# A change to a kernel

A Trainium2 kernel in raw Bass. Each change is traced through the code before it is run; then its result is given, and at the end why.

## The inputs

From the reference program:

~~~python
kernel_name = 'mk_adj_preln_d4_adj_r2_98d958'
~~~

The reference program's inputs, by name, type and shape:

~~~text
x: float32 [5120, 64]
adj: float32 [5120, 5120]
L0_gnn_W_u: float32 [64, 64]
L0_gnn_diag_u: float32 [2048]
L0_gnn_par_u: float32 [2]
L0_gnn_W_i: float32 [64, 64]
L0_gnn_diag_i: float32 [3072]
L0_gnn_par_i: float32 [2]
L0_gnn_ln_gamma: float32 [64]
L0_gnn_ln_beta: float32 [64]
L2_gnn_weights: float32 [4, 64, 64]
L2_gnn_bias: float32 [64]
L3_gnn_W: float32 [64, 64]
L3_gnn_b: float32 [64]
~~~

## The kernel

This version passes the check below. Parts that the changes do not touch are left out, as marked.

~~~python
import concourse.bass as bass
from concourse import mybir
from contextlib import ExitStack
import numpy as np
F32 = mybir.dt.float32
F32R = mybir.dt.float32r
ALU = mybir.AluOpType
ACT = mybir.ActivationFunctionType
AX = mybir.AxisListType
P = 128
N = 5120
D = 64
U = 2048
B = 512
SUB = B // P
NB = N // B
NT = N // P
HALVES = 2
HS = SUB // HALVES
PASSES = 5
SLOTS = 4
LAG = 2
OWN_BANKS = 3
EPS = 1e-5
RD = SUB * D
class Chain:
    def __init__(self, eng, sem):
        self.eng, self.sem, self.n = eng, sem, 0
    def step(self, ins):
        ins.then_inc(self.sem, 1)
        self.n += 1
        self.eng.wait_ge(self.sem, self.n)
WEIGH = [(5,), (3,), (3,), (3, 7), ()]
MAKE = [(4,), (), (2,), (2, 7, 9), ()]
SPLIT = [5, 3, 3, 10, None]
# ... lines 36 to 109 left out
        for i, row in enumerate(self.dual_rows):
# ... lines 111 to 113 left out
    def used_no(self, n):
        return self.dual_no.get(n, self.own_no[n])
    def rows_at(self, step, delay, *passes):
        return [r for r in self.ended.get(step - delay, []) if self.rows[r][0] in passes]
    def turns_at(self, step, delay=0):
        return [(r, j) for r, (p, m) in enumerate(self.rows) for j, d in enumerate(WEIGH[p])
                if self.end_step[p, m] + d == step - delay]
def gnn_stack(nc, x_d, adj_d, wu_d, du_d, pu_d, wi_d, di_d, pi_d, gam_d, bet_d, w2_d, b2_d, w3_d, b3_d, out_d):
    plan = Plan()
    ctx = ExitStack()
    with ctx:
        def sb(name, shape, dt=F32, stack=ctx):
            return stack.enter_context(nc.sbuf_tensor(name, shape, dt))
        def sem(name):
            return ctx.enter_context(nc.semaphore(name))
        adj_t = nc.dram_tensor("adj_t", (NB, NB, P, SUB, B), F32, kind="Internal").ap()
# ... lines 130 to 132 left out
        X = sb("X", [P, NT, D])
        E = sb("E", [P, NT, D])
        R = sb("R", [P, NT, D])
# ... lines 136 to 140 left out
        total = sb("total", [P, NT])
        rstd = sb("rstd", [P, NT])
        minus_half = sb("minus_half", [P, NT])
        gam = sb("gam", [P, D])
        bet = sb("bet", [P, D])
        b2 = sb("b2", [P, D])
        b3 = sb("b3", [P, D])
        w_in = sb("w_in", [D, 2, D])
        w2 = sb("w2", [D, 4, D])
        w3 = sb("w3", [D, D])
        ident = sb("ident", [P, P])
        fold = sb("fold", [P, D])
        with ExitStack() as early:
            raw = sb("raw", [P, NB, SUB, B], F32, early)
            h_acc = sb("h_acc", [P, NB, B], F32, early)
            S = sb("S", [P, NT, D], F32, early)
            ego_t = [sb(f"ego_t{i}", [D, B], F32, early) for i in range(2)]
            sq_early = [sb(f"sq_early{i}", [P, SUB, D], F32, early) for i in range(2)]
        whole += [sb(f"whole{s}", [P, SUB, B]) for s in range(2, SLOTS)]
        high += [sb(f"high{s}", [P, SUB, B], F32R) for s in range(2, SLOTS)]
        low += [sb(f"low{s}", [P, SUB, B], F32R) for s in range(2, SLOTS)]
        part = sb("part", [P, NB, B])
        y_sb = [sb(f"y_sb{i}", [P, B]) for i in range(2)]
        feat_t = [sb(f"feat_t{i}", [D, B]) for i in range(2)]
        cen = [sb(f"cen{i}", [P, SUB, D]) for i in range(2)]
        sq = [sb(f"sq{i}", [P, SUB, D]) for i in range(2)]
        feats = [None, sb("feats1", [P, NT, 2 * D], F32R)]
        feats[0] = sb("feats0", [P, NT, 2 * D], F32R)
        out_rows = sq
        turned = [ctx.enter_context(nc.psum_tensor(f"turned{h}", [P, HS, B], F32)) for h in range(HALVES)]
        acc = [ctx.enter_context(nc.psum_tensor(f"acc{i}", [P, B], F32)) for i in range(2)]
        aux = [ctx.enter_context(nc.psum_tensor(f"aux{i}", [P, B], F32)) for i in range(2)]
        own_bank = [acc[0][:, :], acc[1][:, :], turned[0][:, 0, :]]
        dual_bank = [turned[1][:, 0, :], turned[1][:, 1, :]]
        weighed = turned[0][:, 1, 0:RD].rearrange("p (a d) -> p a d", d=D)
        aux_rows = [a[:, 0:RD].rearrange("p (a d) -> p a d", d=D) for a in aux]
# ... lines 177 to 180 left out
        late_in = sem("late_in")
        x_in = sem("x_in")
        made = sem("made")
# ... lines 184 to 189 left out
        h_added = sem("h_added")
# ... lines 191 to 195 left out
        centred = sem("centred")
        squared = sem("squared")
        var_ready = sem("var_ready")
        pow_ready = sem("pow_ready")
# ... lines 200 to 203 left out
        e_ready = sem("e_ready")
        h_rows = sem("h_rows")
# ... lines 206 to 211 left out
        rows_ready = sem("rows_ready")
        upper_ready = sem("upper_ready")
        feats_ready = sem("feats_ready")
        feat_turned = sem("feat_turned")
        feat_copied = sem("feat_copied")
        feat_mult = sem("feat_mult")
        mult_read = sem("mult_read")
        deg_ready = sem("deg_ready")
        dis_ready = sem("dis_ready")
        out_ready = sem("out_ready")
        out_stored = [sem(f"out_stored{i}") for i in range(2)]
        act_step = sem("act_step")
        dve_step = sem("dve_step")
        pool_step = sem("pool_step")
# ... lines 226 to 229 left out
        WEIGHTS = [(w2[:, 0, :],), (w2[:, 1, :],), (w2[:, 2, :],), (w2[:, 3, :], w3[:, :]), ()]
        SOURCE = [(E,), (R,), (E,), (R, R), ()]
        MADE = [E, R, E, E]
        LN_START = [("start", m) for m in range(NB)]
        LN_H = [x for i in range(NB + 2) for x in ((("h", i),) if i < NB else ()) + ((("x", i - 2),) if i >= 2 else ())]
        LN_PASS = [(p, m) for p, m in plan.rows if p in (0, 3)]
        LN_NO = {x: i for i, x in enumerate(LN_START + LN_H + LN_PASS)}
        def features_made(r, j):
            return NB + plan.made_no[r, j]
        def of(m):
            return slice(m * SUB, (m + 1) * SUB)
        row_shape = [P, SUB, D]
        ego_turning = turned[0][0:D, 0, :]
        ego_product = turned[1][:, 0, 0:RD].rearrange("p (a d) -> p a d", d=D)
        t_t = ego_t[0]
        def over_features(v):
            return v.unsqueeze(2).broadcast_to(row_shape)
        def over_nodes(v):
            return v[:, :].unsqueeze(1).broadcast_to(row_shape)
        N_STEPS = plan.steps
        DUAL_NO = {row: i for i, row in enumerate(plan.dual_rows)}
        TOTAL_TILES = NB * NB
        block = ctx.enter_context(nc.Block())
        @block.sync
        def _(sp):
            sp.dma_start(X[:, :, :], x_v).then_inc(x_in, 16)
            for dst, src in ((diag[:, 0:U // P], du_d.rearrange("(t p) -> p t", p=P)),
                             (diag[:, U // P:NT], di_d.rearrange("(t p) -> p t", p=P)),
                             (par[:, 0:2], pu_d.partition_broadcast(P)), (par[:, 2:4], pi_d.partition_broadcast(P)),
                             (w_in[:, 0, :], wu_d), (w_in[:, 1, :], wi_d)):
                sp.dma_start(dst, src, allow_slow_non_contiguous=True).then_inc(early_in, 16)
            for m in range(NB):
                sp.dma_start(raw[:, m], adj_v[:, m, :, 0, :]).then_inc(raw_in[m], 16)
            def store(g, m):
                sp.wait_ge(half_copied, g * (NB * 2) + (2 * m + 2))
                src = whole[m % 2][:, :, :].rearrange("p a n -> p (a n)")
                dst = adj_t_v[:, m, g] if isinstance(g, int) else \
                    adj_t_v[:, m, bass.ds(g, 1), :].rearrange("p g n -> p (g n)")
                sp.dma_start(dst, src).then_inc(stored[m % 2], 16)
            def load_next(g, m):
                sp.wait_ge(half_turned, g * (NB * 2) + (2 * m + 2))
                src = adj_v[:, m, :, g + 1, :] if isinstance(g, int) else \
                    adj_v[:, m, :, bass.ds(g + 1, 1), :].rearrange("p a g k -> p a (g k)")
                sp.dma_start(raw[:, m], src).then_inc(raw_in[m], 16)
            def group(g):
                for m in range(NB):
                    load_next(g, m)
                    store(g, m)
            group(0)
            with sp.Fori(1, NB - 1) as g:
                group(g)
            for m in range(NB):
                store(NB - 1, m)
            for s in range(2):
                sp.wait_ge(stored[s], 16 * TOTAL_TILES // 2)
            for n, (p, m, k, dual) in enumerate(plan.tiles):
                if n >= SLOTS:
                    sp.wait_ge(low_ready, TOTAL_TILES + n - SLOTS + 1)
                elif n < 2:
                    sp.wait_ge(low_ready, TOTAL_TILES)
                sp.dma_start(whole[n % SLOTS][:, :, :].rearrange("p a n -> p (a n)"), adj_t_v[:, m, k]) \
                    .then_inc(whole_in[n % SLOTS], 16)
        @block.tensor
        def _(pe):
            def multiply(v, slot, bank, start, stop):
                for i in range(SUB):
                    for piece in (high, low):
                        last = nc.tensor.matmul(bank, v[:, i, :], piece[slot][:, i, :],
                                                start=start and i == 0 and piece is high,
                                                stop=stop and i == SUB - 1 and piece is low)
                return last
            def products_for_t(g, m):
                pe.wait_ge(raw_in[m], g * 16 + 16)
                for a in range(SUB):
                    last = nc.tensor.matmul(aux[0][0:D, :], E[:, m * SUB + a, :], raw[:, m, a, :],
                                            start=(m == 0 and a == 0), stop=(m == NB - 1 and a == SUB - 1))
                if m == NB - 1:
                    last.then_inc(t_done, 1)
            pe.wait_ge(made, 3)
            for m in range(NB + 2):
                if m < NB:
                    pe.wait_ge(ego_ready, m + 1)
                    if m >= 1:
                        pe.wait_ge(ego_copied, m)
                    for a in range(SUB):
                        last = nc.tensor.transpose(ego_turning[:, a * P:(a + 1) * P], S[:, m * SUB + a, :], ident[:, :])
                    last.then_inc(ego_turned, 1)
                if 1 <= m <= NB:
                    r = m - 1
# ... lines 319 to 321 left out
                    if r >= 1:
                        pe.wait_ge(e_ready, r)
                    for a in range(SUB):
                        last = nc.tensor.matmul(ego_product[:, a, :], ego_t[r % 2][:, a * P:(a + 1) * P],
                                                w_in[:, 0 if r * B < U else 1, :], start=True, stop=True)
                    last.then_inc(ego_mult, 1)
                if m >= 2:
                    pe.wait_ge(e_ready, m - 1)
                    products_for_t(0, m - 2)
            def turn_half(g, m, h):
                if not (isinstance(g, int) and g * NB + m == 0):
                    pe.wait_ge(half_copied, g * (NB * 2) + (2 * m + h - 1))
                for b in range(HS):
                    for a in range(SUB):
                        last = nc.tensor.transpose(turned[h][:, b, a * P:(a + 1) * P],
                                                   raw[:, m % NB, a, (h * HS + b) * P:(h * HS + b + 1) * P], ident[:, :])
                last.then_inc(half_turned, 1)
            def turn_t(g):
                pe.wait_ge(t_copied, g + 1)
                for b in range(SUB):
                    last = nc.tensor.matmul(aux[1][:, b * D:(b + 1) * D], t_t[:, b * P:(b + 1) * P], ident[0:D, 0:D],
                                            start=True, stop=True)
                last.then_inc(t_turned, 1)
            def group(g, followed=True):
                first = isinstance(g, int) and g == 0
                for m in range(NB):
                    if m + 1 < NB or followed:
                        pe.wait_ge(deg_summed, g * NB + (m + 2))
                        turn_half(g, m + 1, 0)
                        if m == 0:
                            turn_t(g)
                        turn_half(g, m + 1, 1)
                    if m == 0:
                        pe.wait_ge(t_ready, g + 1)
                    pe.wait_ge(low_ready, g * NB + (m + 1))
                    if not (first and m < 2):
                        pe.wait_ge(h_added, g * NB + (m - 1))
                    multiply(t_cur, m % 2, acc[m % 2][:, :], True, True).then_inc(used, 1)
                    if followed:
                        products_for_t(g + 1, m)
            pe.wait_ge(e_ready, NB)
            pe.wait_ge(deg_summed, 1)
            for h in range(HALVES):
                turn_half(0, 0, h)
            group(0)
            with pe.Fori(1, NB - 1) as g:
                group(g)
            group(NB - 1, followed=False)
            pe.wait_ge(h_added, TOTAL_TILES)
            for m in range(NB):
                if m >= 2:
                    pe.wait_ge(centred, LN_NO["h", m - 2] + 1)
                for a in range(SUB):
                    last = nc.tensor.matmul(aux[m % 2][:, a * D:(a + 1) * D], h_acc[:, m, a * P:(a + 1) * P], fold[:, :],
                                            start=True, stop=True)
                last.then_inc(h_rows, 1)
            pe.wait_ge(centred, LN_NO["h", NB - 1] + 1)
            def aux_read(pe, r):
                p = plan.rows[r][0]
                if p == 0:
                    pe.wait_ge(y_read, r + 1)
                elif p == 1:
                    pe.wait_ge(feats_ready, NB + r + 1)
                elif p in (2, 3):
                    pe.wait_ge(rows_ready, features_made(r, 0))
                else:
                    pe.wait_ge(y_read, r - 3 * NB + 1)
            for s in range(N_STEPS):
                n = plan.step_tile[s]
                if n is not None:
                    p, m, k, dual = plan.tiles[n]
                    pe.wait_ge(low_ready, TOTAL_TILES + n + 1)
                    pe.wait_ge(feats_ready, k + 1 if p == 0 else NB + plan.row_no[p - 1, k] + 1)
                    first, last_one = plan.first_own[p, m] == n, plan.last_own[p, m] == n
                    number = NB * p + (m if p % 2 == 0 else NB - 1 - m)
# ... lines 397 to 400 left out
                for r in plan.rows_at(s, 1, *range(PASSES)):
# ... lines 402 to 404 left out
                    for a in range(SUB):
                        last = nc.tensor.matmul(aux[0][:, a * D:(a + 1) * D], y_sb[r % 2][:, a * P:(a + 1) * P],
                                                fold[:, :], start=True, stop=True)
                    last.then_inc(y_rows, 1)
                for r, j in plan.turns_at(s):
                    q, (p, m) = plan.weigh_no[r, j], plan.rows[r]
# ... lines 411 to 419 left out
                for r, j in plan.turns_at(s, 1):
# ... lines 421 to 424 left out
                    for a in range(SUB):
                        last = nc.tensor.matmul(weighed[:, a, :], feat_t[q % 2][:, a * P:(a + 1) * P], WEIGHTS[p][j],
                                                start=True, stop=True)
                    last.then_inc(feat_mult, 1)
                for n in plan.duals_in.get(s, []):
                    p, m, k, _ = plan.tiles[n]
                    row = (p + 1, m)
                    i = DUAL_NO[row]
                    pe.wait_ge(feats_ready, NB + plan.row_no[p, k] + 1)
                    first, last_one = plan.first_dual[row] == n, plan.last_dual[row] == n
                    if first and i >= 2:
                        pe.wait_ge(part_saved, i - 1)
                    multiply(feats[(p + 1) % 2][:, of(k)], n % SLOTS, dual_bank[i % 2], first, last_one) \
                        .then_inc(multiplied, 1)
        @block.scalar
        def _(act):
            chain = Chain(act, act_step)
            def square(row, v, out):
                act.wait_ge(centred, LN_NO[row] + 1)
                nc.scalar.activation(out, v, ACT.Square).then_inc(squared, 1)
            def copy_ego(m):
                act.wait_ge(ego_turned, m + 1)
                if m >= 2:
                    act.wait_ge(ego_mult, m - 1)
                nc.scalar.activation(ego_t[m % 2][:, :], ego_turning, ACT.Copy).then_inc(ego_copied, 1)
            for m in range(NB + 2):
                if m < NB:
                    square(("start", m), R[:, of(m), :], sq_early[m % 2][:, :, :])
                if m >= 2:
                    copy_ego(m - 2)
            for dst, src in ((w3[:, :], w3_d), (w2[:, :, :], w2_d.rearrange("k i o -> i k o")),
                             (gam[:, :], gam_d.partition_broadcast(P)), (bet[:, :], bet_d.partition_broadcast(P)),
                             (b2[:, :], b2_d.partition_broadcast(P)), (b3[:, :], b3_d.partition_broadcast(P))):
                act.dma_start(dst, src).then_inc(late_in, 16)
            def copy_turned(g, m):
                for h in range(HALVES):
                    act.wait_ge(half_turned, g * (NB * 2) + (2 * m + h + 1))
                    if h == 0 and not (isinstance(g, int) and g * NB + m < 2):
                        act.wait_ge(stored[m % 2], g * (16 * NB // 2) + 16 * (m // 2))
                        act.wait_ge(low_ready, g * NB + (m - 1))
                    nc.scalar.activation(whole[m % 2][:, h * HS:(h + 1) * HS, :], turned[h][:, :, :],
                                         ACT.Copy).then_inc(half_copied, 1)
            def take_high(g, m):
                act.wait_ge(half_copied, g * (NB * 2) + (2 * m + 2))
                if not (isinstance(g, int) and g * NB + m < 2):
                    act.wait_ge(used, g * NB + (m - 1))
                nc.scalar.activation(high[m % 2][:, :, :], whole[m % 2][:, :, :], ACT.Copy).then_inc(high_ready, 1)
            def copy_t(g):
                act.wait_ge(t_done, g + 1)
                if not isinstance(g, int) or g > 0:
                    act.wait_ge(t_turned, g)
                nc.scalar.activation(t_t[:, :], aux[0][0:D, :], ACT.Copy).then_inc(t_copied, 1)
            def take_t_high(g):
                act.wait_ge(t_turned, g + 1)
                if not isinstance(g, int) or g > 0:
                    act.wait_ge(used, g * NB)
                nc.scalar.activation(t_cur[:, :, 0:D], aux_rows[1], ACT.Copy).then_inc(t_high, 1)
            def group(g, followed=True):
                take_t_high(g)
                for m in range(1, NB + 1 if followed else NB):
                    copy_turned(g, m)
                    take_high(g, m)
                if followed:
                    copy_t(g + 1)
            copy_t(0)
            copy_turned(0, 0)
            take_high(0, 0)
            group(0)
            with act.Fori(1, NB - 1) as g:
                group(g)
            group(NB - 1, followed=False)
            for i in range(NB + 5):
                if i < NB:
                    square(("h", i), E[:, of(i), :], sq[i % 2][:, :, :])
                if 0 <= i - 2 < NB:
                    square(("x", i - 2), E[:, of(i - 2), :], cen[i % 2][:, :, :])
                if 0 <= i - 4 < NB:
                    act.wait_ge(rows_ready, i - 4 + 1)
                    nc.scalar.activation(feats[0][:, of(i - 4), 0:D], R[:, of(i - 4), :], ACT.Copy).then_inc(upper_ready, 1)
            for s in range(N_STEPS):
                n = plan.step_tile[s]
                if n is not None:
                    slot = n % SLOTS
                    act.wait_ge(whole_in[slot], 16 * (n // SLOTS + 1))
                    if n >= SLOTS:
                        act.wait_ge(multiplied, plan.used_no(n - SLOTS))
                    nc.scalar.activation(high[slot][:, :, :], whole[slot][:, :, :], ACT.Copy).then_inc(high_ready, 1)
                for i in plan.part_saved_in.get(s, []):
                    p, m = plan.dual_rows[i]
                    act.wait_ge(multiplied, plan.dual_no[plan.last_dual[p, m]])
                    act.wait_ge(y_saved, plan.row_no[p - 1, m] + 1)
                    nc.scalar.activation(part[:, m, :], dual_bank[i % 2], ACT.Copy).then_inc(part_saved, 1)
                for r in plan.rows_at(s, 3, 1):
                    p, m = plan.rows[r]
                    act.wait_ge(y_rows, r + 1)
                    nc.scalar.activation(R[:, of(m), :], aux_rows[0], ACT.Copy).then_inc(y_copied, 1)
                    nc.scalar.activation(feats[0][:, of(m), 0:D], aux_rows[0], ACT.Copy).then_inc(upper_ready, 1)
                for r in plan.rows_at(s, 3, 0) + plan.rows_at(s, 6, 3):
                    square(plan.rows[r], cen[r % 2][:, :, :], sq[r % 2][:, :, :])
                for r in plan.rows_at(s, 5, 0) + plan.rows_at(s, 3, 2) + plan.rows_at(s, 10, 3):
                    p, m = plan.rows[r]
                    act.wait_ge(rows_ready, features_made(r, len(MAKE[p]) - 1))
                    nc.scalar.activation(feats[(p + 1) % 2][:, of(m), 0:D], MADE[p][:, of(m), :], ACT.Copy).then_inc(upper_ready, 1)
                for r, j in plan.turns_at(s, 2):
                    q = plan.weigh_no[r, j]
                    act.wait_ge(feat_turned, q + 1)
                    if q >= 2:
                        act.wait_ge(feat_mult, q - 1)
                    nc.scalar.activation(feat_t[q % 2][:, :], aux[1][0:D, :], ACT.Copy).then_inc(feat_copied, 1)
                for r in plan.rows_at(s, 4, 4):
# ... lines 535 to 541 left out
        def _(dve):
            chain = Chain(dve, dve_step)
            stt = nc.vector.scalar_tensor_tensor
            def centre(row, v, m, out):
                chain.step(nc.vector.tensor_reduce(total[:, of(m)], v, AX.X, ALU.add))
                stt(out, over_features(total[:, of(m)]), -1.0 / D, v, ALU.mult, ALU.add).then_inc(centred, 1)
            def variance(row, squares, m):
                dve.wait_ge(squared, LN_NO[row] + 1)
                chain.step(nc.vector.tensor_reduce(rstd[:, of(m)], squares, AX.X, ALU.add))
                nc.vector.tensor_scalar(rstd[:, of(m)], rstd[:, of(m)], 1.0 / D, EPS, ALU.mult, ALU.add).then_inc(var_ready, 1)
            def relu_norm(row, c, m, out):
                dve.wait_ge(pow_ready, LN_NO[row] + 1)
                return stt(out, c, 0.0, over_features(rstd[:, of(m)]), ALU.max, ALU.mult)
            def sum_rows(g, m):
                dve.wait_ge(raw_in[m], g * 16 + 16)
                out = deg_part[:, of(m), g] if isinstance(g, int) else \
                    deg_part[:, of(m), bass.ds(g, 1)].rearrange("p a g -> p (a g)")
                nc.vector.tensor_reduce(out, raw[:, m], AX.X, ALU.add).then_inc(deg_summed, 1)
            dve.wait_ge(x_in, 16)
            for i in range(NB + 4):
                if i < NB:
                    centre(("start", i), X[:, of(i), :], i, R[:, of(i), :])
                if 0 <= i - 1 < NB:
                    variance(("start", i - 1), sq_early[(i - 1) % 2][:, :, :], i - 1)
                if 0 <= i - 2 < NB:
                    m = i - 2
                    chain.step(relu_norm(("start", m), R[:, of(m), :], m, R[:, of(m), :]))
                    if m == 0:
                        dve.wait_ge(early_in, 16 * 6)
                        chain.step(nc.vector.tensor_tensor(par[:, 0:1], par[:, 0:1], par[:, 1:2], ALU.mult))
                        chain.step(nc.vector.tensor_tensor(par[:, 2:3], par[:, 2:3], par[:, 3:4], ALU.mult))
                    nc.vector.tensor_tensor(S[:, of(m), :], R[:, of(m), :], over_features(diag[:, of(m)]),
                                            ALU.mult).then_inc(ego_ready, 1)
                if 0 <= i - 4 < NB:
                    m = i - 4
                    dve.wait_ge(ego_mult, m + 1)
                    stt(E[:, of(m), :], ego_product, par[:, 0:1] if m * B < U else par[:, 2:3], R[:, of(m), :],
                        ALU.mult, ALU.add).then_inc(e_ready, 1)
                    if m < NB - 1:
                        sum_rows(0, m)
            def take_t_rest(g):
                dve.wait_ge(t_high, g + 1)
                nc.vector.tensor_tensor(t_cur[:, :, D:2 * D], aux_rows[1], t_cur[:, :, 0:D].bitcast(F32),
                                        ALU.subtract).then_inc(t_ready, 1)
            def take_low(g, m):
                dve.wait_ge(high_ready, g * NB + (m + 1))
                nc.vector.tensor_tensor(low[m % 2][:, :, :], whole[m % 2][:, :, :],
                                        high[m % 2][:, :, :].bitcast(F32), ALU.subtract).then_inc(low_ready, 1)
            def add_h(g, m):
                dve.wait_ge(used, g * NB + (m + 1))
                if isinstance(g, int) and g == 0:
                    ins = nc.vector.tensor_copy(h_acc[:, m, :], acc[m % 2][:, :])
                else:
                    ins = nc.vector.tensor_tensor(h_acc[:, m, :], acc[m % 2][:, :], h_acc[:, m, :], ALU.add)
                ins.then_inc(h_added, 1)
            def group(g, followed=True):
                take_t_rest(g)
                for m in range(NB):
                    if m + 1 < NB or followed:
                        take_low(g, m + 1)
                    if m == 0 and not (isinstance(g, int) and g == 0):
                        dve.wait_ge(h_added, g * NB)
                    add_h(g, m)
                    if m == 0:
                        sum_rows(g, NB - 1)
                    elif followed:
                        sum_rows(g + 1, m - 1)
            take_low(0, 0)
            group(0)
            with dve.Fori(1, NB - 1) as g:
                group(g)
            group(NB - 1, followed=False)
            dve.wait_ge(late_in, 16 * 6)
            dve.wait_ge(deg_summed, TOTAL_TILES)
            nc.vector.tensor_reduce(dis[:, :], deg_part[:, :, :], AX.X, ALU.add).then_inc(deg_ready, 1)
            for i in range(NB + 5):
                if i < NB:
                    dve.wait_ge(h_rows, i + 1)
                    chain.step(nc.vector.tensor_reduce(total[:, of(i)], aux_rows[i % 2], AX.X, ALU.add))
                    stt(E[:, of(i), :], over_features(total[:, of(i)]), -1.0 / D, aux_rows[i % 2],
                        ALU.mult, ALU.add).then_inc(centred, 1)
                if 0 <= i - 1 < NB:
                    variance(("h", i - 1), sq[(i - 1) % 2][:, :, :], i - 1)
                if 0 <= i - 2 < NB:
                    m = i - 2
                    dve.wait_ge(pow_ready, LN_NO["h", m] + 1)
                    e, x = E[:, of(m), :], X[:, of(m), :]
                    chain.step(nc.vector.tensor_tensor(e, e, over_features(rstd[:, of(m)]), ALU.mult))
                    chain.step(nc.vector.tensor_tensor(e, e, over_nodes(gam), ALU.mult))
                    chain.step(nc.vector.tensor_tensor(e, e, over_nodes(bet), ALU.add))
                    chain.step(nc.vector.tensor_tensor(e, e, R[:, of(m), :], ALU.add))
                    chain.step(nc.vector.tensor_tensor(x, x, e, ALU.add))
                    centre(("x", m), x, m, e)
                if 0 <= i - 3 < NB:
                    variance(("x", i - 3), cen[(i - 3) % 2][:, :, :], i - 3)
                if 0 <= i - 4 < NB:
                    m = i - 4
                    relu_norm(("x", m), E[:, of(m), :], m, R[:, of(m), :]).then_inc(rows_ready, 1)
                if 0 <= i - 5 < NB:
                    m = i - 5
                    dve.wait_ge(upper_ready, m + 1)
                    nc.vector.tensor_tensor(feats[0][:, of(m), D:2 * D], R[:, of(m), :],
                                            feats[0][:, of(m), 0:D].bitcast(F32), ALU.subtract).then_inc(feats_ready, 1)
            def take_rest(r):
                p, m = plan.rows[r]
                dve.wait_ge(upper_ready, NB + r + 1)
                nc.vector.tensor_tensor(feats[(p + 1) % 2][:, of(m), D:2 * D], MADE[p][:, of(m), :],
                                        feats[(p + 1) % 2][:, of(m), 0:D].bitcast(F32), ALU.subtract).then_inc(feats_ready, 1)
            for s in range(N_STEPS):
                n = plan.step_tile[s]
                if n is not None:
                    slot = n % SLOTS
                    dve.wait_ge(high_ready, TOTAL_TILES + n + 1)
                    nc.vector.tensor_tensor(low[slot][:, :, :], whole[slot][:, :, :], high[slot][:, :, :].bitcast(F32),
                                            ALU.subtract).then_inc(low_ready, 1)
                for r in plan.rows_at(s, 10, 3):
                    take_rest(r)
                for r in plan.rows_at(s, 9, 3):
                    p, m = plan.rows[r]
                    dve.wait_ge(feat_mult, plan.weigh_no[r, 1] + 1)
                    g = E[:, of(m), :]
                    nc.vector.tensor_tensor(g, weighed, over_nodes(b3), ALU.add).then_inc(mult_read, 1)
                    dve.wait_ge(mult_read, plan.weigh_no[r, 1] + 1)
                    dve.wait_ge(dis_ready, 1)
                    nc.vector.tensor_tensor(g, g, over_features(dis[:, of(m)]), ALU.mult).then_inc(rows_ready, 1)
                for r in plan.rows_at(s, 7, 3):
                    p, m = plan.rows[r]
                    relu_norm((p, m), cen[r % 2][:, :, :], m, R[:, of(m), :]).then_inc(rows_ready, 1)
                for r in plan.rows_at(s, 6, 3):
                    variance(plan.rows[r], sq[r % 2][:, :, :], plan.rows[r][1])
# ... lines 672 to 729 left out
        def _(pool):
            op = nc.gpsimd
            chain = Chain(pool, pool_step)
            chain.step(op.memset(minus_half[:, :], -0.5))
            chain.step(op.memset(ident[:, :], 0.0))
            chain.step(op.memset(fold[:, :], 0.0))
            op.affine_select(out=ident[:, :], in_=ident[:, :], compare_op=ALU.not_equal, fill=1.0, base=0,
                             pattern=[[-1, P]], channel_multiplier=1).then_inc(made, 1)
            op.affine_select(out=fold[:, :], in_=fold[:, :], compare_op=ALU.not_equal, fill=1.0, base=0,
                             pattern=[[-1, D]], channel_multiplier=1).then_inc(made, 1)
            pool.wait_ge(made, 2)
            op.affine_select(out=fold[:, :], in_=fold[:, :], compare_op=ALU.not_equal, fill=1.0, base=-D,
                             pattern=[[-1, D]], channel_multiplier=1).then_inc(made, 1)
            def raise_variances(rows):
                for row in rows:
                    pool.wait_ge(var_ready, LN_NO[row] + 1)
                    v = rstd[:, of(row[1])]
                    op.tensor_tensor(v, v, minus_half[:, 0:SUB], ALU.pow).then_inc(pow_ready, 1)
            raise_variances(LN_START)
            raise_variances(LN_H)
            pool.wait_ge(deg_ready, 1)
            chain.step(op.tensor_scalar(dis[:, :], dis[:, :], 1.0, None, ALU.add))
            chain.step(op.tensor_scalar(diag[:, :], dis[:, :], 0.0, None, ALU.is_equal))
            chain.step(op.tensor_tensor(dis[:, :], dis[:, :], diag[:, :], ALU.add))
            chain.step(op.tensor_tensor(dis[:, :], dis[:, :], minus_half[:, :], ALU.pow))
            chain.step(op.tensor_scalar(diag[:, :], diag[:, :], -1.0, 1.0, ALU.mult, ALU.add))
            op.tensor_tensor(dis[:, :], dis[:, :], diag[:, :], ALU.mult).then_inc(dis_ready, 1)
            raise_variances(LN_PASS)
_INS = ['x', 'adj', 'L0_gnn_W_u', 'L0_gnn_diag_u', 'L0_gnn_par_u', 'L0_gnn_W_i', 'L0_gnn_diag_i', 'L0_gnn_par_i',
        'L0_gnn_ln_gamma', 'L0_gnn_ln_beta', 'L2_gnn_weights', 'L2_gnn_bias', 'L3_gnn_W', 'L3_gnn_b']
def kernel(**inputs):
# ... lines 761 to 766 left out
    for name in _INS:
        a = _np.ascontiguousarray(inputs[name])
        arrays[f"in_{name}_dram"] = a
        args.append(nc.dram_tensor(f"in_{name}_dram", a.shape, _mybir.dt.from_np(a.dtype), kind="ExternalInput").ap())
    out = nc.dram_tensor("out_dram", (N, D), _mybir.dt.float32, kind="ExternalOutput").ap()
# ... lines 772 to 775 left out
~~~

## The check

Each version is built for the chip and then run in the instruction-level simulator with its race detector on. The run must end, and the outputs must be finite and agree with the reference within bounds. A version can fail by a data race, a semaphore race, a deadlock, NaN or inf, wrong values, a read of memory that it has not written, or a refusal by the build. The simulator fills memory that was never written with NaN and refuses most reads of bytes that still belong to an earlier tile.

## Change 1, to the kernel above

~~~diff
--- before.py
+++ after.py
@@ -150,22 +150,22 @@
         w3 = sb("w3", [D, D])
         ident = sb("ident", [P, P])
         fold = sb("fold", [P, D])
+        fold_centred = sb("fold_centred", [P, D])
+        cen = [sb(f"cen{i}", [P, SUB, D]) for i in range(2)]
+        sq = [sb(f"sq{i}", [P, SUB, D]) for i in range(2)]
         with ExitStack() as early:
             raw = sb("raw", [P, NB, SUB, B], F32, early)
             h_acc = sb("h_acc", [P, NB, B], F32, early)
             S = sb("S", [P, NT, D], F32, early)
             ego_t = [sb(f"ego_t{i}", [D, B], F32, early) for i in range(2)]
-            sq_early = [sb(f"sq_early{i}", [P, SUB, D], F32, early) for i in range(2)]
+        feats = [sb("feats0", [P, NT, 2 * D], F32R)]
         whole += [sb(f"whole{s}", [P, SUB, B]) for s in range(2, SLOTS)]
         high += [sb(f"high{s}", [P, SUB, B], F32R) for s in range(2, SLOTS)]
         low += [sb(f"low{s}", [P, SUB, B], F32R) for s in range(2, SLOTS)]
+        feats.append(sb("feats1", [P, NT, 2 * D], F32R))
         part = sb("part", [P, NB, B])
         y_sb = [sb(f"y_sb{i}", [P, B]) for i in range(2)]
         feat_t = [sb(f"feat_t{i}", [D, B]) for i in range(2)]
-        cen = [sb(f"cen{i}", [P, SUB, D]) for i in range(2)]
-        sq = [sb(f"sq{i}", [P, SUB, D]) for i in range(2)]
-        feats = [None, sb("feats1", [P, NT, 2 * D], F32R)]
-        feats[0] = sb("feats0", [P, NT, 2 * D], F32R)
         out_rows = sq
         turned = [ctx.enter_context(nc.psum_tensor(f"turned{h}", [P, HS, B], F32)) for h in range(HALVES)]
         acc = [ctx.enter_context(nc.psum_tensor(f"acc{i}", [P, B], F32)) for i in range(2)]
@@ -216,6 +216,7 @@
         feat_copied = sem("feat_copied")
         feat_mult = sem("feat_mult")
         mult_read = sem("mult_read")
+        x_ready = sem("x_ready")
         deg_ready = sem("deg_ready")
         dis_ready = sem("dis_ready")
         out_ready = sem("out_ready")
@@ -234,6 +235,7 @@
         LN_H = [x for i in range(NB + 2) for x in ((("h", i),) if i < NB else ()) + ((("x", i - 2),) if i >= 2 else ())]
         LN_PASS = [(p, m) for p, m in plan.rows if p in (0, 3)]
         LN_NO = {x: i for i, x in enumerate(LN_START + LN_H + LN_PASS)}
+        CENTRED_NO = {x: i for i, x in enumerate([x for x in LN_START + LN_H + LN_PASS if x[0] != "h"])}
         def features_made(r, j):
             return NB + plan.made_no[r, j]
         def of(m):
@@ -247,6 +249,7 @@
         def over_nodes(v):
             return v[:, :].unsqueeze(1).broadcast_to(row_shape)
         N_STEPS = plan.steps
+        END_STAGES = NB + 5
         DUAL_NO = {row: i for i, row in enumerate(plan.dual_rows)}
         TOTAL_TILES = NB * NB
         block = ctx.enter_context(nc.Block())
@@ -305,7 +308,7 @@
                                             start=(m == 0 and a == 0), stop=(m == NB - 1 and a == SUB - 1))
                 if m == NB - 1:
                     last.then_inc(t_done, 1)
-            pe.wait_ge(made, 3)
+            pe.wait_ge(made, 4)
             for m in range(NB + 2):
                 if m < NB:
                     pe.wait_ge(ego_ready, m + 1)
@@ -342,6 +345,17 @@
                     last = nc.tensor.matmul(aux[1][:, b * D:(b + 1) * D], t_t[:, b * P:(b + 1) * P], ident[0:D, 0:D],
                                             start=True, stop=True)
                 last.then_inc(t_turned, 1)
+            def end_of_layer(i):
+                if i < NB:
+                    pe.wait_ge(h_added, TOTAL_TILES - NB + i + 1)
+                    if i >= 2:
+                        pe.wait_ge(squared, LN_NO["h", i - 2] + 1)
+                    for a in range(SUB):
+                        last = nc.tensor.matmul(aux[i % 2][:, a * D:(a + 1) * D], h_acc[:, i, a * P:(a + 1) * P],
+                                                fold_centred[:, :], start=True, stop=True)
+                    last.then_inc(h_rows, 1)
+                if i == NB:
+                    pe.wait_ge(squared, LN_NO["h", NB - 1] + 1)
             def group(g, followed=True):
                 first = isinstance(g, int) and g == 0
                 for m in range(NB):
@@ -359,6 +373,8 @@
                     multiply(t_cur, m % 2, acc[m % 2][:, :], True, True).then_inc(used, 1)
                     if followed:
                         products_for_t(g + 1, m)
+                    elif m >= 1:
+                        end_of_layer(m - 1)
             pe.wait_ge(e_ready, NB)
             pe.wait_ge(deg_summed, 1)
             for h in range(HALVES):
@@ -367,15 +383,6 @@
             with pe.Fori(1, NB - 1) as g:
                 group(g)
             group(NB - 1, followed=False)
-            pe.wait_ge(h_added, TOTAL_TILES)
-            for m in range(NB):
-                if m >= 2:
-                    pe.wait_ge(centred, LN_NO["h", m - 2] + 1)
-                for a in range(SUB):
-                    last = nc.tensor.matmul(aux[m % 2][:, a * D:(a + 1) * D], h_acc[:, m, a * P:(a + 1) * P], fold[:, :],
-                                            start=True, stop=True)
-                last.then_inc(h_rows, 1)
-            pe.wait_ge(centred, LN_NO["h", NB - 1] + 1)
             def aux_read(pe, r):
                 p = plan.rows[r][0]
                 if p == 0:
@@ -387,6 +394,8 @@
                 else:
                     pe.wait_ge(y_read, r - 3 * NB + 1)
             for s in range(N_STEPS):
+                if NB - 1 + s < END_STAGES:
+                    end_of_layer(NB - 1 + s)
                 n = plan.step_tile[s]
                 if n is not None:
                     p, m, k, dual = plan.tiles[n]
@@ -440,7 +449,10 @@
         def _(act):
             chain = Chain(act, act_step)
             def square(row, v, out):
-                act.wait_ge(centred, LN_NO[row] + 1)
+                if row[0] == "h":
+                    act.wait_ge(h_rows, row[1] + 1)
+                else:
+                    act.wait_ge(centred, CENTRED_NO[row] + 1)
                 nc.scalar.activation(out, v, ACT.Square).then_inc(squared, 1)
             def copy_ego(m):
                 act.wait_ge(ego_turned, m + 1)
@@ -449,7 +461,7 @@
                 nc.scalar.activation(ego_t[m % 2][:, :], ego_turning, ACT.Copy).then_inc(ego_copied, 1)
             for m in range(NB + 2):
                 if m < NB:
-                    square(("start", m), R[:, of(m), :], sq_early[m % 2][:, :, :])
+                    square(("start", m), R[:, of(m), :], sq[m % 2][:, :, :])
                 if m >= 2:
                     copy_ego(m - 2)
             for dst, src in ((w3[:, :], w3_d), (w2[:, :, :], w2_d.rearrange("k i o -> i k o")),
@@ -479,11 +491,24 @@
                 if not isinstance(g, int) or g > 0:
                     act.wait_ge(used, g * NB)
                 nc.scalar.activation(t_cur[:, :, 0:D], aux_rows[1], ACT.Copy).then_inc(t_high, 1)
+            def end_of_layer(i):
+                if i < NB:
+                    act.wait_ge(h_rows, i + 1)
+                    nc.scalar.activation(E[:, of(i), :], aux_rows[i % 2], ACT.Copy)
+                    square(("h", i), aux_rows[i % 2], sq[i % 2][:, :, :])
+                if 0 <= i - 2 < NB:
+                    square(("x", i - 2), E[:, of(i - 2), :], cen[i % 2][:, :, :])
+                if 0 <= i - 4 < NB:
+                    act.wait_ge(rows_ready, i - 4 + 1)
+                    nc.scalar.activation(feats[0][:, of(i - 4), 0:D], R[:, of(i - 4), :], ACT.Copy).then_inc(upper_ready, 1)
             def group(g, followed=True):
                 take_t_high(g)
-                for m in range(1, NB + 1 if followed else NB):
-                    copy_turned(g, m)
-                    take_high(g, m)
+                for m in range(1, NB + 1):
+                    if m < NB or followed:
+                        copy_turned(g, m)
+                        take_high(g, m)
+                    if not followed and m >= 2:
+                        end_of_layer(m - 2)
                 if followed:
                     copy_t(g + 1)
             copy_t(0)
@@ -493,14 +518,6 @@
             with act.Fori(1, NB - 1) as g:
                 group(g)
             group(NB - 1, followed=False)
-            for i in range(NB + 5):
-                if i < NB:
-                    square(("h", i), E[:, of(i), :], sq[i % 2][:, :, :])
-                if 0 <= i - 2 < NB:
-                    square(("x", i - 2), E[:, of(i - 2), :], cen[i % 2][:, :, :])
-                if 0 <= i - 4 < NB:
-                    act.wait_ge(rows_ready, i - 4 + 1)
-                    nc.scalar.activation(feats[0][:, of(i - 4), 0:D], R[:, of(i - 4), :], ACT.Copy).then_inc(upper_ready, 1)
             for s in range(N_STEPS):
                 n = plan.step_tile[s]
                 if n is not None:
@@ -509,6 +526,8 @@
                     if n >= SLOTS:
                         act.wait_ge(multiplied, plan.used_no(n - SLOTS))
                     nc.scalar.activation(high[slot][:, :, :], whole[slot][:, :, :], ACT.Copy).then_inc(high_ready, 1)
+                if NB - 1 + s < END_STAGES:
+                    end_of_layer(NB - 1 + s)
                 for i in plan.part_saved_in.get(s, []):
                     p, m = plan.dual_rows[i]
                     act.wait_ge(multiplied, plan.dual_no[plan.last_dual[p, m]])
@@ -562,7 +581,7 @@
                 if i < NB:
                     centre(("start", i), X[:, of(i), :], i, R[:, of(i), :])
                 if 0 <= i - 1 < NB:
-                    variance(("start", i - 1), sq_early[(i - 1) % 2][:, :, :], i - 1)
+                    variance(("start", i - 1), sq[(i - 1) % 2][:, :, :], i - 1)
                 if 0 <= i - 2 < NB:
                     m = i - 2
                     chain.step(relu_norm(("start", m), R[:, of(m), :], m, R[:, of(m), :]))
@@ -594,6 +613,29 @@
                 else:
                     ins = nc.vector.tensor_tensor(h_acc[:, m, :], acc[m % 2][:, :], h_acc[:, m, :], ALU.add)
                 ins.then_inc(h_added, 1)
+            def end_of_layer(i):
+                if 0 <= i - 1 < NB:
+                    variance(("h", i - 1), sq[(i - 1) % 2][:, :, :], i - 1)
+                if 0 <= i - 2 < NB:
+                    m = i - 2
+                    dve.wait_ge(pow_ready, LN_NO["h", m] + 1)
+                    e, x = E[:, of(m), :], X[:, of(m), :]
+                    chain.step(nc.vector.tensor_tensor(e, e, over_features(rstd[:, of(m)]), ALU.mult))
+                    chain.step(nc.vector.tensor_tensor(e, e, over_nodes(gam), ALU.mult))
+                    if m == 0:
+                        dve.wait_ge(x_ready, 1)
+                    chain.step(nc.vector.tensor_tensor(x, x, e, ALU.add))
+                    centre(("x", m), x, m, e)
+                if 0 <= i - 3 < NB:
+                    variance(("x", i - 3), cen[(i - 3) % 2][:, :, :], i - 3)
+                if 0 <= i - 4 < NB:
+                    m = i - 4
+                    relu_norm(("x", m), E[:, of(m), :], m, R[:, of(m), :]).then_inc(rows_ready, 1)
+                if 0 <= i - 5 < NB:
+                    m = i - 5
+                    dve.wait_ge(upper_ready, m + 1)
+                    nc.vector.tensor_tensor(feats[0][:, of(m), D:2 * D], R[:, of(m), :],
+                                            feats[0][:, of(m), 0:D].bitcast(F32), ALU.subtract).then_inc(feats_ready, 1)
             def group(g, followed=True):
                 take_t_rest(g)
                 for m in range(NB):
@@ -606,42 +648,16 @@
                         sum_rows(g, NB - 1)
                     elif followed:
                         sum_rows(g + 1, m - 1)
+                    if not followed and m >= 1:
+                        end_of_layer(m - 1)
             take_low(0, 0)
             group(0)
             with dve.Fori(1, NB - 1) as g:
                 group(g)
+            dve.wait_ge(late_in, 16 * 6)
             group(NB - 1, followed=False)
-            dve.wait_ge(late_in, 16 * 6)
             dve.wait_ge(deg_summed, TOTAL_TILES)
             nc.vector.tensor_reduce(dis[:, :], deg_part[:, :, :], AX.X, ALU.add).then_inc(deg_ready, 1)
-            for i in range(NB + 5):
-                if i < NB:
-                    dve.wait_ge(h_rows, i + 1)
-                    chain.step(nc.vector.tensor_reduce(total[:, of(i)], aux_rows[i % 2], AX.X, ALU.add))
-                    stt(E[:, of(i), :], over_features(total[:, of(i)]), -1.0 / D, aux_rows[i % 2],
-                        ALU.mult, ALU.add).then_inc(centred, 1)
-                if 0 <= i - 1 < NB:
-                    variance(("h", i - 1), sq[(i - 1) % 2][:, :, :], i - 1)
-                if 0 <= i - 2 < NB:
-                    m = i - 2
-                    dve.wait_ge(pow_ready, LN_NO["h", m] + 1)
-                    e, x = E[:, of(m), :], X[:, of(m), :]
-                    chain.step(nc.vector.tensor_tensor(e, e, over_features(rstd[:, of(m)]), ALU.mult))
-                    chain.step(nc.vector.tensor_tensor(e, e, over_nodes(gam), ALU.mult))
-                    chain.step(nc.vector.tensor_tensor(e, e, over_nodes(bet), ALU.add))
-                    chain.step(nc.vector.tensor_tensor(e, e, R[:, of(m), :], ALU.add))
-                    chain.step(nc.vector.tensor_tensor(x, x, e, ALU.add))
-                    centre(("x", m), x, m, e)
-                if 0 <= i - 3 < NB:
-                    variance(("x", i - 3), cen[(i - 3) % 2][:, :, :], i - 3)
-                if 0 <= i - 4 < NB:
-                    m = i - 4
-                    relu_norm(("x", m), E[:, of(m), :], m, R[:, of(m), :]).then_inc(rows_ready, 1)
-                if 0 <= i - 5 < NB:
-                    m = i - 5
-                    dve.wait_ge(upper_ready, m + 1)
-                    nc.vector.tensor_tensor(feats[0][:, of(m), D:2 * D], R[:, of(m), :],
-                                            feats[0][:, of(m), 0:D].bitcast(F32), ALU.subtract).then_inc(feats_ready, 1)
             def take_rest(r):
                 p, m = plan.rows[r]
                 dve.wait_ge(upper_ready, NB + r + 1)
@@ -654,6 +670,8 @@
                     dve.wait_ge(high_ready, TOTAL_TILES + n + 1)
                     nc.vector.tensor_tensor(low[slot][:, :, :], whole[slot][:, :, :], high[slot][:, :, :].bitcast(F32),
                                             ALU.subtract).then_inc(low_ready, 1)
+                if NB - 1 + s < END_STAGES:
+                    end_of_layer(NB - 1 + s)
                 for r in plan.rows_at(s, 10, 3):
                     take_rest(r)
                 for r in plan.rows_at(s, 9, 3):
@@ -740,12 +758,19 @@
             pool.wait_ge(made, 2)
             op.affine_select(out=fold[:, :], in_=fold[:, :], compare_op=ALU.not_equal, fill=1.0, base=-D,
                              pattern=[[-1, D]], channel_multiplier=1).then_inc(made, 1)
+            pool.wait_ge(made, 3)
+            op.tensor_scalar(fold_centred[:, :], fold[:, :], -1.0 / D, None, ALU.add).then_inc(made, 1)
             def raise_variances(rows):
                 for row in rows:
                     pool.wait_ge(var_ready, LN_NO[row] + 1)
                     v = rstd[:, of(row[1])]
                     op.tensor_tensor(v, v, minus_half[:, 0:SUB], ALU.pow).then_inc(pow_ready, 1)
             raise_variances(LN_START)
+            pool.wait_ge(e_ready, NB)
+            pool.wait_ge(late_in, 16 * 6)
+            chain.step(op.tensor_tensor(X[:, :, :], X[:, :, :], R[:, :, :], ALU.add))
+            op.tensor_tensor(X[:, :, :], X[:, :, :], bet[:, :].unsqueeze(1).broadcast_to([P, NT, D]), ALU.add) \
+                .then_inc(x_ready, 1)
             raise_variances(LN_H)
             pool.wait_ge(deg_ready, 1)
             chain.step(op.tensor_scalar(dis[:, :], dis[:, :], 1.0, None, ALU.add))
~~~

### Trace

1. The diff in order.
   - SBUF: `fold_centred` is new. `cen`/`sq` move ahead of `early`, and `sq_early` goes. `feats0` and `feats1` are placed among the reused bytes.
   - Names: `x_ready`, `CENTRED_NO`, `END_STAGES`. PE waits for `made` 4.
   - PE: the fold of `h_acc` becomes `end_of_layer(i)`, run in group 9 and in steps 0 to 5, with `fold_centred` into `aux[i % 2]`.
   - ACT: "h" squares wait on `h_rows` and read PSUM; a copy `aux` -> `E` is added; start squares go to `sq`.
   - DVE: centring of "h" rows goes, the bet and R adds go, and `late_in` is awaited before group 9. The stages run at loop trips m >= 1.
   - Pool: makes `fold_centred`, then adds R and bet into X and increments `x_ready`.

2. Space. After `early`, the old bytes are 49152 (slots 2, 3) + 20480 (`part`) + 8192 (`y_sb`, `feat_t`) + 4096 (`cen`, `sq`) + 40960 (`feats`) = 122880. The new peak is 256 + 4096 + 118784 = 123136, since `early` itself is now 116736. Growth is 256 bytes. Lines 136 to 140 are left out, so the exact total cannot be formed; growth is small.

3. Does `feats0` overwrite live bytes? It lies over `raw` bytes 0 to 20479, that is `raw[0]`, `raw[1]` and half of `raw[2]`. PE reads these last in `turn_half(9, 2, h)`, trip m=1 of group 9, before `end_of_layer(0)` on the same queue. DVE's last `sum_rows(9, 9)` is at m=0. ACT's first write to `feats0` is in stage 4, after `rows_ready` 1, which descends from `h_rows` 1. Slots 2 and 3 are loaded after `low_ready` 100, when the last turns have been copied. `feats1` and `part` cover `h_acc`, whose last PE read is stage 9 at s=0, ahead of the pass products that lead to their writes. These overlaps are ordered.

4. Arithmetic. `fold` has ones at p=d and p=d+64. Subtracting 1/64 everywhere gives h_d minus the sum over both halves divided by 64, which is the centred row. X + R + bet, then + e*rstd*gam, equals the old sum. `bet` is loaded under `late_in` 96, awaited by Pool. `e_ready` 10 orders Pool after DVE's reads of X and writes of R, and DVE waits `x_ready` 1 before touching X. The new Pool operands are all in SBUF, so they are legal for GpSimd.

5. Counts. `centred` now counts start, x and pass rows, and `CENTRED_NO` lists exactly those. `squared`, `var_ready` and `pow_ready` keep h0, h1, h2, x0, h3, x1, ...; ACT stage i does h i then x i-2, and DVE stage i does variance h i-1 then x i-3. Both match. Uses of `centred` in omitted lines cannot be checked.

6. PSUM `aux`. PE stage 0 at m=1 writes `aux[0]`; `turn_t(9)` already waited for `t_copied` 10. `aux[1]` was read by ACT and DVE before `t_ready` 10, which PE awaited at m=0. Later writes wait for the square of h i-2, and the E copy precedes that square on ACT, whose queue the Trainium skill's PSUM page calls strict FIFO. No bank is shared unguarded.

7. Deadlock? ACT trip m does `take_high(9, m)` and then stage m-2, needing `h_rows` from PE trip m-1. DVE trip m does `take_low(9, m+1)`, needing ACT trip m+1 before its stage, and then stage m-1, needing h m-2 squared by ACT at trip m. For m=4, each need points at an earlier item of the other queue. At the end, s=0 runs stage 9 and s=5 stage 14 on all three. No cycle appears.

8. The removed wait: what else did `centred` guard for "h" squares? ACT square h i writes `sq[i % 2]`; DVE variance h i-2 reads the same buffer. Formerly `centred` for h i came after that variance in DVE order. Now the square waits only `h_rows` i+1. PE stage i waits `h_added` 90+i+1 and `squared` for h i-2.

9. Middle trip, i=5: ACT ran stage 4 first, with `square(("x", 2), ...)` waiting on `centred`. DVE stage 4 issues variance h3 (the reader of `sq[1]`) before centring x2. This case is closed by the x square, and the same holds for every i >= 3.

10. Trip i=2: ACT stage 1 has no x square, since 1-2 is negative, so that cover is missing. Other covers are tested.
   - DVE trip m=2 is `take_low(9, 3)` (`low_ready` 94), `add_h(9, 2)` (`h_added` 93), then `end_of_layer(1)` = variance h0, whose `tensor_reduce` reads `sq[0]`.
   - PE trip m=3 waits `low_ready` 94 and `h_added` 92, then stage 2 waits `h_added` 93 and `squared` for h0. Both DVE increments precede variance h0. The `squared` count says the square was written, not that it was read.
   - ACT trip m=4 waits in `copy_turned(9, 4)` for `low_ready` 93 and `stored`, and in `take_high(9, 4)` for `used` 93. The `stored` waits depend on half copies and DMA only. `deg_summed` reached 100 at DVE m=0.
   - ACT stage 2 then waits `h_rows` 3 and writes `sq[0]`.
   The first DVE increment after variance h0's reduce is its own `dve_step`, then `var_ready` for h0 and `low_ready` 95, and none of these is awaited by ACT or PE before this write. The read and the write of `sq[0]` have no order between them.

11. Could Pool supply the order? Pool raises h0 after `var_ready`, but `pow_ready` is awaited only by DVE. It adds nothing on ACT. The suspicion of step 8 stands for i=2 alone.

12. Neighbouring buffer `cen`: square x i-2 waits on a centring that DVE issues after variance x i-4 of the previous stage, so it is ordered. Start squares in `sq` keep the `centred` wait, which follows variance of start m-2.

13. Weighing: numbers, counts, overlaps and liveness hold. The one fault is the write-after-read on `sq[0]` between ACT's square of h2 and DVE's reduce of h0. In time the reduce may well finish first, leaving values right, but a detector that follows semaphores would meet two unordered accesses on any schedule. The forecast is a data race in SBUF.

Verdict before the run: it fails with a data race (chance of passing: 10 in 100).

### Result

The version failed with a data race.

~~~text
RaceCondition: Single-core race (core 0)
WRITE(sq0) without proper synchronization with prior op READ(sq0) which is DVE instruction #370, but this WRITE is only synchronized with DVE instructions through #369.
Prior Instruction I-10359 : DVE TensorReduce wait:S[squared]>=11 out=[dt.float32@rstd_set:[[40, 128], [1, 4]]] in=[dt.float32@sq0_set:[[256, 128], [64, 4], [1, 64]]] op=AluOpType.add axis=AxisListType.X  update:S[dve_step]++1
Current Instruction I-8450 : ACT Activation wait:S[h_rows]>=3 out=[dt.float32@sq0_set:[[256, 128], [1, 256]]] in=[dt.float32@aux0_set:[[512, 128], [1, 256]], 0, 1, 0] func=ActivationFunctionType.Square  update:S[squared]++1
~~~

## Trying a fix

Step 10 found this fault. The WRITE(sq0) is ACT's h2 square, with `h_rows` >= 3; the prior READ(sq0) is DVE's #370, the h0 variance reduce, with `squared` >= 11. ACT is synchronized only through #369. A wait on `var_ready` in `square` supplies the missing order.

~~~diff
--- before.py
+++ after.py
@@ -452,4 +452,6 @@
                 if row[0] == "h":
                     act.wait_ge(h_rows, row[1] + 1)
+                    if row[1] >= 2:
+                        act.wait_ge(var_ready, LN_NO["h", row[1] - 2] + 1)
                 else:
                     act.wait_ge(centred, CENTRED_NO[row] + 1)
~~~

DVE increments `var_ready` only after `chain.step` has waited for the reduce, so count 11 orders the h0 read before the h2 write; later h rows get the same cover. The count order h0, h1, h2, x0 matches `LN_NO`. ACT stage i needs DVE stage i-1, whose `take_low(9, i + 1)` needs only ACT trip i+1, before trip i+2, so no cycle appears. Space is unchanged. A hidden fault in the early steps or left-out lines remains the main risk. Chance of passing: 87 in 100.

The patched version passed the check.

The pass confirms that a wait on `var_ready` ends the race and that no fault behind it trips the check; the patched version was not run on a chip. It cures the fault. From i = 3 the added wait repeats order that the x square already gave. What it gives up is any overlap of h2's square with h0's variance. No other printed place needs mending. The risk placed in left-out lines did not show.

## Why change 1 failed

The deciding rule, from the code and the message: when another engine makes a buffer's next write, that write must be ordered after the buffer's last read by waits, which may be earlier ones or pass through another engine. `squared` reports the write of a square, not its reading, and `h_rows` carries only PE's own work and what PE had waited for.

In the passing kernel DVE itself centred h2 after the variance of h0, so `centred` covered the read.

A chip has the same gap: the Trainium skill's architecture page says engines run in parallel and unsynced access is a real hazard. An early write could give h0 the wrong variance. Whether the timing on a chip ever exposes it was not tested.

The trace in hindsight. The forecast of a data race was right. Step 10 decided it, by following each wait at i = 2. Step 9 rightly closed i >= 3, and the patched version adds nothing for `cen`, as step 12 expects. Recounted, these hold: 123136 and 116736 bytes, `low_ready` 94 and 93, `h_added` 93 and 92. The pass of the patched version settles the doubts on space in step 2, on deadlock in step 7 and on the left-out `centred` uses in step 5, for the check only.

To carry over. When work moves off an engine and a wait on its semaphore is replaced, list the reads and writes that the old wait also ordered, and test the first trips, where a neighbouring stage's wait does not yet exist.
